# A change to a kernel

A Trainium2 kernel in raw Bass. Each change is traced through the code before it is run; then its result is given, and at the end why.

## The inputs

From the reference program:

~~~python
kernel_name = 'mk_seq_preln_d1_jaxref_r8_a8cc95'
~~~

The reference program's inputs, by name, type and shape:

~~~text
L0_attn_x: float32 [1, 2048, 256]
L0_attn_w_qkv: float32 [384, 256]
L0_attn_w_proj: float32 [256, 256]
L0_attn_q_gain: float32 [16]
L0_ffn_w_router: float32 [256, 8]
L0_ffn_w1: float32 [8, 256, 176]
L0_ffn_w2: float32 [8, 176, 256]
L0_ffn_w3: float32 [8, 256, 176]
L0_ffn_ws1: float32 [256, 352]
L0_ffn_ws2: float32 [352, 256]
L0_ffn_ws3: float32 [256, 352]
~~~

## The kernel

This version passes the check below. Parts that the changes do not touch are left out, as marked.

~~~python
from contextlib import ExitStack
import numpy as np
import concourse.bass as bass
from concourse import mybir
ALU = mybir.AluOpType
ACT = mybir.ActivationFunctionType
AX = mybir.AxisListType.X
F32 = mybir.dt.float32
F32R = mybir.dt.float32r
BF16 = mybir.dt.bfloat16
I32 = mybir.dt.int32
P = 128
T = 2048
D = 256
KD = D // P
NT = T // P
CH = 512
TPC = CH // P
NC = T // CH
NH, NKV, HD = 16, 4, 16
HPG = NH // NKV
# ... lines 22 to 27 left out
E, F, FS = 8, 176, 352
# ... lines 29 to 32 left out
TILES = (2 * T - E) // P + E
NYO = 4
SPARE = TILES - 2 * T // P
ROWS = E * T + SPARE * P
PADS = 15
ID, WEIGHT = D, D + 1
ROW = D + 2
RMS_EPS = 1.1920929e-07
LN_EPS = 1e-05
SCALE = HD ** -0.5
SMALL_STEPS = 11
EXP_LOW, EXP_HIGH = -80.0, 70.0
NPB = 4
NSB = 3
LAG = 2
UNITS = [(j, kt) for j in range(NC) for kt in range(TPC * (j + 1))]
NU = len(UNITS)
LAST_OF = [max(u for u, (c, _) in enumerate(UNITS) if c == j) for j in range(NC)]
ROUNDS = NC
QKD = (HS + 1) * HD
HI, LO = 0, 1
Q_PARTS, K_PARTS = (HI, LO, HI), (HI, HI, LO)
MOVES = 2 * len(Q_PARTS) + len(K_PARTS)
K_BY_ACT = 2
PIECES = [("shared", k) for k in range(KD)] + [("shared down",)]
PIECES += [("up", w, k, half) for w in range(2) for k in range(KD) for half in range(2)]
PIECES += [("down", h, pair) for h in range(2) for pair in range(E // 2)]
SHARED_PIECES, EARLY_PIECES, POOL_PIECES = KD + 1, 9, 15
PIECE_COLS = 3 * D
NST = 2
RES_AFTER = {4: 1, 7: 2, 8: 3}
CONSTS = 24
NXG = 8
NEXT_ROUNDS = {26 + 2 * r: [("round", 1, r)] for r in range(ROUNDS)}
FIRST_GROUP = {
    0: [("round", 0, 1)], 4: [("out", 0, 0)], 8: [("round", 0, 2)], 12: [("out", 0, 1)], 16: [("round", 0, 3)],
    24: [("out", 0, 2)], **{30 + 2 * r: [("round", 1, r)] for r in range(ROUNDS)}, NU - 1: [("weights",)],
}
MID_GROUP = {1: [("out", 1, 3)], 4: [("out", 0, 0)], 12: [("out", 0, 1)], 24: [("out", 0, 2)], **NEXT_ROUNDS}
LAST_GROUP = {
    1: [("out", 1, 3)], 4: [("out", 0, 0)], 5: [("step", 0, 0)], 6: [("step", 1, 0)], 8: [("step", 2, 0)],
    9: [("step", 3, 0)], 12: [("out", 0, 1)], 14: [("step", 4, 0)], 15: [("step", 5, 0)], 16: [("step", 0, 1)],
    17: [("step", 1, 1)], 18: [("step", 6, 0)], 19: [("step", 2, 1)], 20: [("step", 3, 1)], 22: [("step", 7, 0)],
    24: [("out", 0, 2)], 26: [("step", 4, 1)], 27: [("step", 5, 1)], 28: [("step", 0, 2)], 29: [("step", 1, 2)],
    30: [("step", 6, 1)], 31: [("step", 2, 2)], 32: [("step", 3, 2)], 34: [("step", 7, 1)], 37: [("step", 4, 2)],
}
STEPS = 8
AFTER = {
    (0, 0): [("out", 0, 3), ("step", 5, 2)], (1, 0): [("step", 6, 2), ("step", 0, 3), ("step", 1, 3)],
    (2, 0): [("step", 2, 3)], (2, 1): [("step", 3, 3)], (3, 0): [("step", 7, 2)],
    (5, 0): [("step", 4, 3), ("step", 5, 3)], (6, 0): [("step", 6, 3)], (7, 1): [("step", 7, 3)],
}
def uses(schedule):
    return sum(len(v) for v in schedule.values())
X_FIRST = 1
X_MID = X_FIRST + uses(FIRST_GROUP)
X_LAST = X_MID + (NKV - 2) * uses(MID_GROUP)
def round_use(g, c):
    if g == 0 and c == 0:
        return 1
    schedule, base = (FIRST_GROUP, X_FIRST) if g < 2 else (MID_GROUP, X_MID + (g - 2) * uses(MID_GROUP))
    before = [v for u in sorted(schedule) for v in schedule[u]]
    return base + before.index(("round", min(g, 1), c)) + 1
def moved(g, c):
    return 16 * (MOVES + (2 if c == 0 else 0)) * (g + 1) - (16 * len(K_PARTS) if c < K_BY_ACT else 0)
ORDER = [v for u in sorted(LAST_GROUP) for v in LAST_GROUP[u]] + [v for u in sorted(AFTER) for v in AFTER[u]]
LATE_PIECE_AT = {1: 9, 2: 10, 3: 11, 4: 12, 5: 13, 6: 14, 8: 15, 9: 16, 11: 17, 12: 18}
EXP_AT = {19: 0, 31: 1}
EXP_AFTER = {1: 2, 6: 3}
LOW_PIECES = {3: range(0, 3), 11: range(3, 5), 23: range(5, EARLY_PIECES)}
def shared_rows(m):
    return P if m < SH - 1 else FS - (SH - 1) * P
def first_col(u):
    j, kt = UNITS[u]
    return max(0, kt - TPC * j) * P
def on_diagonal(u):
    j, kt = UNITS[u]
    return kt >= TPC * j
def build(nc, x, w_qkv, w_proj, q_gain, w_router, w1, w2, w3, ws1, ws2, ws3, rope_cos, rope_sin, out):
    x_t = x.rearrange("a (t p) d -> (a p) t d", p=P)
    out_t = out.rearrange("a (t p) d -> (a p) t d", p=P)
    with ExitStack() as ctx:
        def sb(name, shape, dt, where=ctx):
            return where.enter_context(nc.sbuf_tensor(name, shape, dt))
        def sem(name):
            return ctx.enter_context(nc.semaphore(name))
        ident = sb("ident", [P, P], F32)
        ident_b = sb("ident_b", [P, P], BF16)
        below = sb("below", [P, E, E], F32)
# ... lines 122 to 124 left out
        levels = sb("levels", [P, NT], F32)
# ... lines 126 to 130 left out
        stats = sb("stats", [P, NT, 6], F32)
        y_scale = sb("y_scale", [P, NT], F32)
# ... lines 133 to 137 left out
        ints = sb("ints", [P, TILES], I32)
        slots = sb("slots", [P, 2, 2, TPC], I32)
# ... lines 140 to 142 left out
        tile_e = sb("tile_e", [P, TILES], I32)
        tile_r = sb("tile_r", [P, TILES], I32)
        mv = sb("mv", [P, NT, 2], F32)
        sm = sb("sm", [P, 5, NT * HS], F32)
        x_aff = sb("x_aff", [P, 2, NT], F32)
        y_sb = sb("y_sb", [P, NT, D], F32)
        v_sb = sb("v_sb", [P, NT, VW], F32)
# ... lines 150 to 153 left out
        qk = sb("qk", [P, 2, PAIRS + 1, T], F32R, attn)
# ... lines 155 to 181 left out
        yo = sb("yo", [P, NYO, D], F32, moe)
        moe.close()
        xs_of = [xs_0, xs_1, xs_0, xs_3]
        sb("hold_parity", [P, (PAIRS + 1) * T], F32)
        prep = ExitStack()
        qkv = sb("qkv", [P, NT, QKV], F32, prep)
        over = ExitStack()
        x_sb = sb("x_sb", [P, NT, D], F32, over)
        over.close()
        qT = sb("qT", [P, 2, T], F32R, prep)
        wk_a = sb("wk_a", [P, NT, HS, HD], F32, prep)
        wk_b = sb("wk_b", [P, NT, HS + 1, HD], F32, prep)
        wk_c = sb("wk_c", [P, NT, HS, HD], F32, prep)
        part1 = sb("part1", [P, QKV * D // P], BF16, prep)
        part2 = sb("part2", [P, QKV * D // P + QKV * D // P // GROUP], BF16, prep)
        xT_hi = sb("xT_hi", [P, 2, KD, CH], F32R, prep)
        xT_lo = sb("xT_lo", [P, 2, KD, CH], F32R, prep)
        tern = sb("tern", [P, 2, 3, D], BF16, prep)
        wload = sb("wload", [P, 2, 3, D], F32, prep)
        wb_proj = sb("wb_proj", [P, 2 * D], BF16, prep)
        cos_sb = sb("cos_sb", [P, NT, HD], F32, prep)
        sin_sb = sb("sin_sb", [P, NT, HD], F32, prep)
        gain = sb("gain", [P, NH], F32, prep)
        shift = sb("shift", [P, NH], F32, prep)
        small_w = sb("small_w", [P, 3, NH], F32, prep)
        shift_rows = sb("shift_rows", [P, NH, HD], F32, prep)
        shT = sb("shT", [P, 2, P], F32R, prep)
        wqT = sb("wqT", [P, KD, QKV], F32R, prep)
        pads = sb("pads", [P, 1, ROW], F32, prep)
        pad_ids = sb("pad_ids", [P, ROWS // P, 1], I32, prep)
        prep.close()
        over_x2 = ExitStack()
        yfin = sb("yfin", [P, NC, 2, TPC, D], F32, over_x2)
        over_x2.close()
        x2T = sb("x2T", [P, NC, 2, KD, CH], F32R)
        w13_hi = sb("w13_hi", [P, KD, E, UP], F32R)
        w13_lo = sb("w13_lo", [P, KD, E, UP], F32R)
        ws_hi = sb("ws_hi", [P, KD, 2, FS], F32R)
        ws_lo = sb("ws_lo", [P, KD, 2, FS], F32R)
        ws2_hi = sb("ws2_hi", [P, SH, D], F32R)
        ws2_lo = sb("ws2_lo", [P, SH, D], F32R)
        stage = sb("stage", [P, NST, PIECE_COLS], F32)
        x2T_hi, x2T_lo = ([x2T[:, NC - 1 - j, h] for j in range(NC)] for h in range(2))
        ps = ctx.enter_context(nc.psum_tensor("ps", [P, 8, CH], F32))
        O_BANK, X_BANK = 6, 7
        xb = ps[:, X_BANK, :].bitcast(BF16)
        ld_w = [sem("ld_w_qkv"), sem("ld_w_proj")]
        ld_x = [sem(f"ld_x{c}") for c in range(NC)]
        ld_small = sem("ld_small")
        ld_stage = [sem(f"ld_stage{i}") for i in range(NST)]
        ld_res = sem("ld_res")
        st_out = sem("st_out")
        consts = sem("consts")
        small_done = sem("small_done")
        pool_passed = sem("pool_passed")
        dve_passed = sem("dve_passed")
        vseq = sem("vseq")
        wb_ready = sem("wb_ready")
        sign_ready = sem("sign_ready")
# ... lines 241 to 248 left out
        qkv_psum = sem("qkv_psum")
        qkv_ready = sem("qkv_ready")
        rot_ready = sem("rot_ready")
        shift_psum = sem("shift_psum")
        shift_ready = sem("shift_ready")
        ones_ready = sem("ones_ready")
        hi_taken = sem("hi_taken")
        ld_qk = [sem(f"ld_qk{c}") for c in range(NC)]
        ld_first_k = [sem(f"ld_first_k{c}") for c in range(K_BY_ACT)]
        x_full = sem("x_full")
        x_free = sem("x_free")
        v_ready = sem("v_ready")
        s_ready = sem("s_ready")
        exp_done = sem("exp_done")
        mask_done = sem("mask_done")
        pv_done = sem("pv_done")
        o_copied = sem("o_copied")
        piece_hi = sem("piece_hi")
        piece_done = sem("piece_done")
        yT_hi_ready = sem("yT_hi_ready")
        x2_ready = sem("x2_ready")
        x2T_hi_ready = sem("x2T_hi_ready")
        logit_ready = sem("logit_ready")
        score_ready = sem("score_ready")
        sel_ready = sem("sel_ready")
        slots_ready = sem("slots_ready")
        ids_ready = sem("ids_ready")
        zeroed = sem("zeroed")
        copied_pool = sem("copied_pool")
        copied_act = sem("copied_act")
        padded = sem("padded")
        sent = [sem(f"sent{j}") for j in range(NC)]
        h1_ready = sem("h1_ready")
        h3_ready = sem("h3_ready")
        sil_ready = sem("sil_ready")
        hid_ready = sem("hid_ready")
        hid_hi_ready = sem("hid_hi_ready")
        hid_lo_ready = sem("hid_lo_ready")
        down_done = sem("down_done")
        evicted = sem("evicted")
        rows_ready = sem("rows_ready")
        experts_ready = sem("experts_ready")
        ld_xg = [sem(f"ld_xg{i}") for i in range(NXG)]
        xt_psum = sem("xt_psum")
        xt_hi_ready = sem("xt_hi_ready")
        xt_lo_ready = sem("xt_lo_ready")
        up_psum = sem("up_psum")
        sil2_ready = sem("sil2_ready")
        hid2_ready = sem("hid2_ready")
        ht_psum = sem("ht_psum")
        ht_hi_ready = sem("ht_hi_ready")
        ht_lo_ready = sem("ht_lo_ready")
        y_psum = sem("y_psum")
        yl_ready = sem("yl_ready")
        yo_ready = sem("yo_ready")
        landed = [sem(f"landed{i}") for i in range(NYO)]
        ld_fin = [sem(f"ld_fin{c}") for c in range(NC)]
        fin_ready = sem("fin_ready")
        rows_d = nc.dram_tensor("rows_by_expert", (ROWS, ROW), F32, kind="Internal").ap()
        pair_d = nc.dram_tensor("pair_out", (2 * T + ROWS, D), F32, kind="Internal").ap()
        qk_f, qT_f, shT_f = (t[:].bitcast(F32) for t in (qk, qT, shT))
        def move_q(queue, g, c, hf, want, done):
            cs = slice(c * CH, (c + 1) * CH)
            for n, part in enumerate(Q_PARTS):
                if part == want:
                    queue.dma_start(qk_f[n:P:4, (g + 1) % 2, hf, cs],
                                    qT_f[2 * HD * hf:2 * HD * (hf + 1), part, cs]).then_inc(done, 16)
        def move_k(queue, g, c, want, done):
            cs = slice(c * CH, (c + 1) * CH)
            for n, part in enumerate(K_PARTS):
                if part == want:
                    queue.dma_start(qk_f[n:P:4, (g + 1) % 2, PAIRS, cs], qT_f[HPG * HD:QKD, part, cs]).then_inc(done, 16)
        def step_use(n, j):
            return X_LAST + ORDER.index(("step", n, j)) + 1
        def bank_of(use):
            after_attention = use - X_LAST - len(ORDER) + uses(AFTER)
            return O_BANK if after_attention > 1 and after_attention % 2 == 0 else X_BANK
        def line(ap):
            return ap.rearrange("p t h d -> p (t h d)")
        def weight_parts(n, size):
            wb = (part1[:], wb_proj[:])[n]
            mag = (line(wk_a[:]), wload[:, 0, :, :].rearrange("p r d -> p (r d)"))[n]
            sign = wload[:, n, :, :].rearrange("p r d -> p (r d)")
            return wb[:, 0:size], mag[:, 0:size], sign[:, 0:size]
        def piece_parts(n):
            buf = stage[:, n % NST, :]
            kind, *at = PIECES[n]
            if kind == "shared":
                k, = at
                return [(buf[:, 0:2 * FS].rearrange("p (w f) -> p w f", w=2), ws_hi[:, k], ws_lo[:, k])]
            if kind == "shared down":
# ... lines 340 to 342 left out
            if kind == "up":
# ... lines 344 to 355 left out
        def _(sp):
            sp.dma_start(x_sb[:, 0:TPC, :], x_t[:, 0:TPC, :]).then_inc(ld_x[0], 16)
            sp.dma_start(wload[:, 0, :, :], w_qkv.rearrange("(r p) d -> p r d", p=P)).then_inc(ld_w[0], 16)
            for c in range(1, NC):
                sp.dma_start(x_sb[:, TPC * c:TPC * (c + 1), :], x_t[:, TPC * c:TPC * (c + 1), :]).then_inc(ld_x[c], 16)
            sp.dma_start(gain[:], q_gain.partition_broadcast(P)).then_inc(ld_small, 16)
            sp.dma_start(wr_f[:], w_router.rearrange("(k p) e -> p k e", p=P)).then_inc(ld_small, 16)
            sp.dma_start(cos_sb[:], rope_cos.rearrange("(t p) d -> p t d", p=P)).then_inc(ld_small, 16)
            sp.dma_start(sin_sb[:], rope_sin.rearrange("(t p) d -> p t d", p=P)).then_inc(ld_small, 16)
            sp.dma_start(wload[:, 1, 0:2, :], w_proj.rearrange("(r p) d -> p r d", p=P)).then_inc(ld_w[1], 16)
            def move_shifts(g):
                for hf in range(2):
                    half, row = divmod((2 * g + hf) * 2 * HD, P)
                    sp.dma_start(qk_f[3:P:4, (g + 1) % 2, hf, :].rearrange("p (a c) -> p a c", c=P),
                                 shT_f[row:row + 2 * HD, half, :].unsqueeze(1).broadcast_to([2 * HD, T // P, P])
                                 ).then_inc(ld_qk[0], 16)
            def move(g, c):
                if g == 0 and c == 0:
                    move_shifts(g)
                for want, ready, at in ((HI, hi_taken, NC * g + c + 1), (LO, x_free, round_use(g, c))):
                    sp.wait_ge(ready, at)
                    for hf in range(2):
                        move_q(sp, g, c, hf, want, ld_qk[c])
                    if g > 0 or c >= K_BY_ACT:
                        move_k(sp, g, c, want, ld_qk[c])
                if g > 0 and c == 0:
                    move_shifts(g)
            def clear_rows(b0, b1):
                for b in range(b0, b1):
                    sp.dma_start(rows_d[b * PADS * P:(b + 1) * PADS * P, :].rearrange("(k p) c -> p k c", p=P),
                                 pads[:].broadcast_to([P, PADS, ROW])).then_inc(zeroed, 16)
            blocks = ROWS // (PADS * P)
            sp.wait_ge(ones_ready, 2)
            sp.wait_ge(shift_ready, 1)
            for c in range(NC):
                move(0, c)
            sp.wait_ge(consts, CONSTS)
            clear_rows(0, 3)
            for c in range(NC):
                move(1, c)
            sp.wait_ge(s_ready, 2 * NU)
            clear_rows(3, blocks)
            for c in range(NC):
                move(2, c)
            sp.wait_ge(zeroed, 16 * blocks)
            for b in range(blocks):
                sp.dma_start(rows_d[b * PADS * P:(b + 1) * PADS * P, ID:ID + 1].rearrange("(k p) c -> p k c", p=P),
                             pad_ids[:, b * PADS:(b + 1) * PADS, :].bitcast(F32),
                             allow_slow_non_contiguous=True).then_inc(padded, 16)
            for c in range(NC):
                move(3, c)
            sp.wait_ge(s_ready, 2 * NU * (NKV - 1))
            sp.dma_start(res[:], x_t[:, 0:TPC, :]).then_inc(ld_res, 16)
            sp.wait_ge(x_free, X_LAST)
            for c in range(NC):
                sp.wait_ge(ld_qk[c], moved(NKV - 1, c))
            for n, (kind, *at) in enumerate(PIECES):
                if n >= NST:
                    sp.wait_ge(piece_done, n - NST + 1)
                buf, done = stage[:, n % NST, :], ld_stage[n % NST]
                if kind == "shared":
                    k, = at
                    for w, src in enumerate((ws1, ws3)):
                        sp.dma_start(buf[:, w * FS:(w + 1) * FS], src[k * P:(k + 1) * P, :]).then_inc(done, 16)
                elif kind == "shared down":
                    for m in range(SH):
                        r = shared_rows(m)
                        sp.dma_start(buf[0:r, m * D:(m + 1) * D], ws2[m * P:m * P + r, :]).then_inc(done, 16)
                elif kind == "up":
                    w, k, half = at
                    sp.dma_start(buf[:, 0:E // 2 * F].rearrange("p (e f) -> p e f", f=F),
                                 (w1, w3)[w][half * E // 2:(half + 1) * E // 2, k * P:(k + 1) * P, :].rearrange(
                                     "e d f -> d e f")).then_inc(done, 16)
                else:
                    h, pair = at
                    sp.dma_start(buf[0:FH, 0:2 * D].rearrange("p (e d) -> p e d", d=D),
                                 w2[2 * pair:2 * pair + 2, h * FH:(h + 1) * FH, :].rearrange("e f d -> f e d")
                                 ).then_inc(done, 16)
                if n in RES_AFTER:
                    j = RES_AFTER[n]
                    sp.wait_ge(x_free, step_use(3, j - 1))
                    sp.dma_start(res[:], x_t[:, j * TPC:(j + 1) * TPC, :]).then_inc(ld_res, 16)
            sp.wait_ge(rows_ready, 1)
            for j in range(NC):
                sp.wait_ge(sent[j], 16 * 2 * TPC)
            for i in range(TILES):
                row = nc.sync.value_load(tile_r[0:1, i:i + 1], min_val=0, max_val=ROWS - P)
                if i >= NXG:
                    last_use = i - NXG
                    sp.wait_ge(landed[last_use % NYO], 16 * (last_use // NYO + 1))
                sp.dma_start(xg[:, i % NXG, :], rows_d[bass.ds(row, P), :]).then_inc(ld_xg[i % NXG], 16)
            for b in range(NYO):
                sp.wait_ge(landed[b], 16 * len(range(b, TILES, NYO)))
            for c in range(NC):
                for w in range(2):
                    sp.dma_start(yfin[:, c, w], pair_d[w * T + c * CH:w * T + (c + 1) * CH, :].rearrange(
                        "(t p) d -> p t d", p=P)).then_inc(ld_fin[c], 16)
            for c in range(NC):
                sp.wait_ge(fin_ready, c + 1)
                sp.dma_start(out_t[:, c * TPC:(c + 1) * TPC, :], y_sb[:, c * TPC:(c + 1) * TPC, :]).then_inc(st_out, 16)
            sp.wait_ge(st_out, 16 * NC)
        @block.gpsimd
        def _(pool):
            nc.gpsimd.memset(ident[:], 0.0).then_inc(consts, 1)
            nc.gpsimd.memset(ident_b[:], 0.0).then_inc(consts, 1)
            for t in (below, upto, before_b, ones_b):
                nc.gpsimd.memset(t[:], 1.0).then_inc(consts, 1)
            for t in (v_sb, sel_b, pads, shift_rows):
                nc.gpsimd.memset(t[:], 0.0).then_inc(consts, 1)
            pool.wait_ge(consts, 10)
            nc.gpsimd.memset(v_sb[:, :, HD:HD + 1], 1.0).then_inc(consts, 1)
            for t in (ident, ident_b):
                nc.gpsimd.affine_select(out=t[:], in_=t[:], compare_op=ALU.not_equal, fill=1.0, base=0,
                                        pattern=[[-1, P]], channel_multiplier=1).then_inc(consts, 1)
            for t, keep in ((below, ALU.is_gt), (upto, ALU.is_ge)):
                nc.gpsimd.affine_select(out=t[:], in_=t[:], compare_op=keep, fill=0.0, base=0,
                                        pattern=[[1, E], [-1, E]], channel_multiplier=0).then_inc(consts, 1)
            nc.gpsimd.affine_select(out=before_b[:], in_=before_b[:], compare_op=ALU.is_gt, fill=0.0, base=0,
                                    pattern=[[1, P]], channel_multiplier=-1).then_inc(consts, 1)
            numbered = 16
            nc.gpsimd.iota(pad_ids[:, :, 0], pattern=[[P, ROWS // P]], base=2 * T, channel_multiplier=1).then_inc(consts, 1)
            for to, n, step in ((levels[:], NT, P), (numbers[:], TILES, 1), (bases[:], E, T)):
                nc.gpsimd.iota(ints[:, 0:n], pattern=[[step, n]], base=0, channel_multiplier=0).then_inc(consts, 1)
                pool.wait_ge(consts, numbered + 2)
                nc.gpsimd.tensor_copy(to, ints[:, 0:n]).then_inc(consts, 1)
                pool.wait_ge(consts, numbered + 3)
                numbered += 2
            assert numbered == CONSTS - 2
            nc.gpsimd.tensor_copy(reach[:], bases[:]).then_inc(consts, 1)
            pool.wait_ge(ld_small, 64)
            steps = {"n": 0}
            def small(ins):
                steps["n"] += 1
                ins.then_inc(small_done, 1)
                pool.wait_ge(small_done, steps["n"])
            G = nc.gpsimd
            bound, minus, over = small_w[:, 0, :], small_w[:, 1, :], small_w[:, 2, :]
            small(G.tensor_scalar(bound, gain[:], float(HD), 0.0, ALU.mult, ALU.max))
            small(G.tensor_scalar(minus, gain[:], -float(HD), 0.0, ALU.mult, ALU.max))
            small(G.tensor_tensor(bound, bound, minus, ALU.add))
            small(G.tensor_scalar(over, bound, -2.0, (EXP_HIGH - EXP_LOW) / SCALE, ALU.mult, ALU.add))
            small(G.tensor_scalar(over, over, 0.0, -1.0, ALU.max, ALU.mult))
            small(G.tensor_scalar(over, over, EXP_HIGH / SCALE, 0.0, ALU.add, ALU.max))
            small(G.tensor_tensor(shift[:], over, bound, ALU.subtract))
            small(G.tensor_copy(shift_rows[:, :, 0].bitcast(F32R), shift[:]))
            small(G.tensor_tensor(shift_rows[:, :, 1], shift[:], shift_rows[:, :, 0], ALU.subtract))
            small(G.tensor_copy(wr[:, :, 0, :], wr_f[:]))
            small(G.tensor_tensor(wr[:, :, 1, :], wr_f[:], wr[:, :, 0, :].bitcast(F32), ALU.subtract))
            assert steps["n"] == SMALL_STEPS
            for par in range(2):
# ... lines 506 to 511 left out
                ins.then_inc(xn_ready, 1)
            def mask(g, u):
                pool.wait_ge(exp_done, NSB + 2 * NU * g + 2 * (u + 1))
                pool.sem_inc(pool_passed, 1)
                c0 = first_col(u)
                t = prob[:, u % NPB, :, c0:c0 + P]
                nc.gpsimd.affine_select(out=t, in_=t, compare_op=ALU.is_ge, fill=0.0, base=0,
                                        pattern=[[0, HPG], [1, P]], channel_multiplier=-1).then_inc(mask_done, 1)
            def low_piece(n):
                pool.wait_ge(piece_hi, n + 1)
                for src, hi, lo in piece_parts(n):
                    ins = nc.gpsimd.tensor_tensor(lo, src, hi.bitcast(F32), ALU.subtract)
                ins.then_inc(piece_done, 1)
            with pool.Fori(0, NKV - 1) as g:
                for u in range(NU):
                    if on_diagonal(u):
                        mask(g, u)
            def number_rows(j):
                if j == 2:
                    pool.wait_ge(sent[0], 16 * 2 * TPC)
                if j == 0:
                    pool.wait_ge(x_full, step_use(0, 0))
                nc.gpsimd.iota(xs_of[j][:, :, :, ID].bitcast(I32), pattern=[[T, 2], [P, TPC]], base=j * CH,
                               channel_multiplier=1).then_inc(ids_ready, 1)
            def second_copy(j):
                pool.wait_ge(x2_ready, j + 1)
                nc.gpsimd.tensor_copy(xs_of[j][:, 1, :, 0:D], xs_of[j][:, 0, :, 0:D]).then_inc(copied_pool, 1)
            def send_rows(j, part):
                if part == 0:
                    pool.wait_ge(padded, 16 * (ROWS // (PADS * P)))
                    pool.wait_ge(ids_ready, j + 1)
                    if j < 2:
                        pool.wait_ge(copied_pool, j + 1)
                    else:
                        pool.wait_ge(copied_act, j - 1)
                    pool.wait_ge(slots_ready, j + 1)
                for t in range(2 * part, 2 * part + 2):
                    for w in range(2):
                        nc.gpsimd.indirect_dma_start(
                            out=rows_d, out_offset=bass.IndirectOffsetOnAxis(ap=slots[:, j % 2, w, t:t + 1], axis=0),
                            in_=xs_of[j][:, w, t, :], in_offset=None).then_inc(sent[j], 16)
            for u in range(NU):
                if on_diagonal(u):
                    mask(NKV - 1, u)
                for n in LOW_PIECES.get(u, ()):
                    if n == 5:
                        send_rows(0, 0)
                        send_rows(0, 1)
                        second_copy(1)
                    if n == 4:
                        second_copy(0)
                    low_piece(n)
                if u == 8:
                    number_rows(0)
                    number_rows(1)
            number_rows(2)
            number_rows(3)
            send_rows(1, 0)
            send_rows(1, 1)
# ... lines 571 to 602 left out
            for i in range(TILES):
                pool.wait_ge(yo_ready, i + 1)
                nc.gpsimd.indirect_dma_start(
                    out=pair_d, out_offset=bass.IndirectOffsetOnAxis(ap=xg[:, i % NXG, ID:ID + 1].bitcast(I32), axis=0),
                    in_=yo[:, i % NYO, :], in_offset=None).then_inc(landed[i % NYO], 16)
        @block.scalar
        def _(act):
# ... lines 610 to 649 left out
            def exps(g, u):
                c0 = first_col(u)
                for hf in range(2):
                    n = 2 * u + hf
                    act.wait_ge(s_ready, 2 * NU * g + n + 1)
                    if hf == 0:
                        act.wait_ge(pv_done, NU * g + u + 1)
# ... lines 657 to 674 left out
            def steps(events):
                for kind, *args in events:
                    if kind == "step" and args[0] in (0, 1, 4, 5):
                        high_part(*args)
            for u in range(NU):
# ... lines 680 to 682 left out
            with act.Fori(1, NKV - 1) as g:
                for u in range(NU):
                    exps(g, u)
            for u in range(NU):
# ... lines 687 to 701 left out
            act.wait_ge(pv_done, NPB + NU * NKV)
# ... lines 703 to 749 left out
        def _(dve):
            chain = {"n": 0, "base": 0}
            def link(ins):
                chain["n"] += 1
                ins.then_inc(vseq, 1)
                dve.wait_ge(vseq, chain["base"] + chain["n"])
            def looped(turn, per_turn):
                chain["before"] = chain["base"] + chain["n"]
                chain["base"], chain["n"] = chain["before"] + turn * per_turn, 0
            def loop_ends(turns, per_turn):
                assert chain["n"] == per_turn, (chain["n"], per_turn)
                chain["base"], chain["n"] = chain["before"] + turns * per_turn, 0
            V = nc.vector
            def rsqrt(n, src, mult, eps):
                a, i, y, t = (sm[:, q, 0:n] for q in (0, 1, 3, 2))
                link(V.tensor_scalar(a, src, mult, eps, ALU.mult, ALU.add))
                link(V.tensor_single_scalar(i.bitcast(I32), a.bitcast(I32), 1, ALU.logical_shift_right))
                link(V.tensor_scalar(y.bitcast(I32), i.bitcast(I32), -1.0, float(0x5f3759df), ALU.mult, ALU.add))
# ... lines 768 to 843 left out
            def scale_qk(g, t0, t1):
                nt, n = t1 - t0, (t1 - t0) * HS
                q, k = columns_qk(g, t0, t1)
                b = wk_b[:, t0:t1]
                rs = rsqrt(n, sm[:, 4, 0:n], 1.0 / HD, RMS_EPS).rearrange("p (t h) -> p t h", h=HS)
                gq = gain[:, bass.ds(g * HPG, HPG)].unsqueeze(1).broadcast_to([P, nt, HPG])
                link(V.tensor_tensor(rs[:, :, 0:HPG], rs[:, :, 0:HPG], gq, ALU.mult))
                V.tensor_tensor(b[:, :, 0:HPG, :], q, rs[:, :, 0:HPG].unsqueeze(3).broadcast_to([P, nt, HPG, HD]),
                                ALU.mult)
                link(V.tensor_tensor(b[:, :, HPG, :], k, rs[:, :, HPG:HS].broadcast_to([P, nt, HD]), ALU.mult))
            def norm_qk(g, t0, t1):
                squares_qk(g, t0, t1)
                scale_qk(g, t0, t1)
            def rotate(t0, t1):
                nt = t1 - t0
                a, b, c = wk_a[:, t0:t1], wk_b[:, t0:t1], wk_c[:, t0:t1]
                flat = lambda ap: ap.rearrange("p t h d -> p t (h d)")
                cos = cos_sb[:, t0:t1].unsqueeze(2).broadcast_to([P, nt, HS, HD])
                V.tensor_tensor(a, b[:, :, 0:HS], cos, ALU.mult)
                for to, frm in ((0, half), (half, 0)):
                    sin = sin_sb[:, t0:t1, to:to + half].unsqueeze(2).broadcast_to([P, nt, HS, half])
                    ins = V.tensor_tensor(c[:, :, :, to:to + half], b[:, :, 0:HS, frm:frm + half], sin, ALU.mult)
                link(ins)
                V.tensor_tensor(flat(b[:, :, 0:HPG]), flat(a[:, :, 0:HPG]), flat(c[:, :, 0:HPG]), ALU.add)
                twice = lambda ap: ap[:, :, HPG, :].unsqueeze(2).broadcast_to([P, nt, 2, HD])
                link(V.tensor_tensor(b[:, :, HPG:, :], twice(a), twice(c), ALU.add))
                dve.sem_inc(rot_ready, 1)
            xuse = {"base": 0, "n": 0}
            def next_use():
                xuse["n"] += 1
                dve.wait_ge(x_full, xuse["base"] + xuse["n"])
            def take_round(g, c):
                next_use()
                if not (isinstance(g, int) and g == 0):
                    dve.wait_ge(ld_qk[c], moved(g - 1, c))
                    if c < K_BY_ACT:
                        dve.wait_ge(ld_first_k[c], 16 * len(K_PARTS))
                hi, lo = (qT[0:QKD, part, c * CH:(c + 1) * CH] for part in range(2))
                link(V.tensor_copy(hi, ps[0:QKD, X_BANK, :]))
                dve.sem_inc(hi_taken, 1)
                V.tensor_tensor(lo, ps[0:QKD, X_BANK, :], hi.bitcast(F32), ALU.subtract).then_inc(x_free, 1)
            def values(g):
                dve.wait_ge(pv_done, NPB + NU * g)
                V.tensor_copy(v_sb[:, :, 0:HD], qkv[:, :, bass.ds(g * HD + (NH + NKV) * HD, HD)]
                              ).then_inc(v_ready, 1)
            def copy_output(g, j):
                dve.wait_ge(pv_done, NPB + NU * g + LAST_OF[j] + 1)
                V.tensor_copy(o_sb[:], ps[:, O_BANK, :]).then_inc(o_copied, 1)
            def take_output(g, j):
                next_use()
                o = ps[:, X_BANK, :].rearrange("p (t h d) -> p t h d", t=TPC, h=HPG)
                link(V.reciprocal(rec[:], o[:, :, :, HD]))
                for t in range(TPC):
                    ins = V.tensor_tensor(
                        y_sb[:, TPC * j + t, bass.ds(g * HPG * HD, HPG * HD)].rearrange("p (h d) -> p h d", d=HD),
                        o[:, t, :, 0:HD], rec[:, t, :].unsqueeze(2).broadcast_to([P, HPG, HD]), ALU.mult)
                ins.then_inc(x_free, 1)
            def output(g, j):
                copy_output(g, j)
                take_output(g, j)
            dve.wait_ge(consts, CONSTS)
            dve.wait_ge(ld_small, 64)
            dve.wait_ge(shift_psum, 1)
            V.tensor_copy(shT[:], ps[:, X_BANK, 0:2 * P].rearrange("p (a c) -> p a c", c=P)).then_inc(shift_ready, 1)
            dve.wait_ge(qkv_ready, TPC)
            norm_qk(0, 0, TPC)
            rotate(0, TPC)
            low_part_x(1)
            take_round(0, 0)
            low_part_x(2)
            round_weights(1, D // P)
            dve.wait_ge(qkv_ready, 2 * TPC)
            squares_qk(0, TPC, 2 * TPC)
            low_part_x(3)
            scale_qk(0, TPC, 2 * TPC)
            dve.wait_ge(qkv_ready, NT)
            values(0)
            rotate(TPC, 2 * TPC)
            squares_qk(0, 2 * TPC, NT)
            for c in range(1, NC):
                take_round(0, c)
                if c == 1:
                    copy_output(0, 0)
                    scale_qk(0, 2 * TPC, NT)
                    take_output(0, 0)
                if c == 2:
                    output(0, 1)
                if c < NC - 1:
                    rotate(TPC * (c + 1), TPC * (c + 2))
            norm_qk(1, 0, NT)
            output(0, NC - 2)
            rotate(0, NT)
            group_scales(1, D // P)
            ternary(1, D // P)
            for c in range(NC):
                take_round(1, c)
            copy_output(0, NC - 1)
            values(1)
            next_use()
            V.tensor_copy(wpT[:].rearrange("p k c -> p (k c)"), xb[:, 0:KD * D]).then_inc(x_free, 1)
            assert xuse["n"] == X_MID, xuse
            PER_GROUP = 26
            with dve.Fori(1, NKV - 1) as g:
                looped(g - 1, PER_GROUP)
                xuse["base"], xuse["n"] = X_MID + (g - 1) * uses(MID_GROUP), 0
                take_output(g - 1, NC - 1)
                output(g, 0)
                norm_qk(g + 1, 0, NT)
                output(g, 1)
                rotate(0, NT)
                output(g, 2)
                for c in range(NC):
                    take_round(g + 1, c)
                copy_output(g, NC - 1)
                values(g + 1)
                assert xuse["n"] == uses(MID_GROUP)
                loop_ends(NKV - 2, PER_GROUP)
            xuse["base"], xuse["n"] = X_LAST, 0
# ... lines 962 to 983 left out
            def next_bank():
                next_use()
                return bank_of(xuse["base"] + xuse["n"])
# ... lines 987 to 1056 left out
            def list_tiles():
                count, tiles, back = tl[:, 0], tl[:, 1], tl[:, 2]
                wide = cmp_[:].rearrange("p a t e f -> p (a t e f)")
                over = wide[:, 0:E * NT].rearrange("p (e k) -> p e k", k=NT)
                link(V.tensor_tensor(count, reach[:], bases[:], ALU.subtract))
                link(V.tensor_tensor(over, count.unsqueeze(2).broadcast_to([P, E, NT]),
                                     levels[:].unsqueeze(1).broadcast_to([P, E, NT]), ALU.is_gt))
                link(V.tensor_reduce(tiles, over, AX, ALU.add))
                prefix = wide[:, 0:E * E].rearrange("p (e f) -> p e f", f=E)
                V.tensor_scalar(back, tiles, -float(P), float(T), ALU.mult, ALU.add)
# ... lines 1067 to 1096 left out
            take_output(g - 1, NC - 1)
            high_piece(0)
            high_piece(1)
            output(g, 0)
# ... lines 1101 to 1109 left out
            output(g, 1)
# ... lines 1111 to 1124 left out
            copy_output(g, 2)
            row_stats(1, LN)
            take_output(g, 2)
# ... lines 1128 to 1145 left out
            copy_output(g, 3)
            take_output(g, 3)
# ... lines 1148 to 1185 left out
            assert X_LAST + len(ORDER) == xuse["base"] + xuse["n"]
# ... lines 1187 to 1226 left out
        def _(pe):
# ... lines 1228 to 1231 left out
            pe.wait_ge(consts, CONSTS)
# ... lines 1233 to 1264 left out
            xuse = {"base": 0, "n": 0}
            def next_use():
                pe.wait_ge(x_free, xuse["base"] + xuse["n"])
                xuse["n"] += 1
            def turn_round(c, parts):
                pe.wait_ge(rot_ready, parts)
                if isinstance(xuse["base"], int) and xuse["base"] + xuse["n"] == 0:
                    pe.wait_ge(shift_ready, 1)
                    xuse["n"] += 1
                else:
                    next_use()
                for t in range(TPC):
                    ins = nc.tensor.transpose(ps[0:QKD, X_BANK, t * P:(t + 1) * P],
                                              wk_b[:, TPC * c + t, :, :].rearrange("p h d -> p (h d)"), ident[:])
                ins.then_inc(x_full, 1)
# ... lines 1280 to 1290 left out
            turn_round(0, 1)
# ... lines 1292 to 1295 left out
            pe.wait_ge(qkv_ready, NT)
            def scores(g, u, par):
                j, kt = UNITS[u]
                c0 = first_col(u)
                for hf in range(2):
                    n = 2 * u + hf
                    prev = n - NSB if n >= NSB else [q - 2 * NU for q in range(2 * NU) if q % NSB == n][-1]
                    pe.wait_ge(exp_done, NSB + 2 * NU * g + prev + 1)
                    if hf == 0 and kt == 0:
                        pe.wait_ge(ld_qk[j], moved(g, j))
                        if g == 0 and j < K_BY_ACT:
                            pe.wait_ge(ld_first_k[j], 16 * len(K_PARTS))
                    for h in range(2):
                        rows = slice(SLOT * h, SLOT * (h + 1))
                        ins = M(ps[:, 2 * (n % NSB) + h, c0:CH], qk[rows, par, PAIRS, kt * P:(kt + 1) * P],
                                qk[rows, par, hf, j * CH + c0:(j + 1) * CH], start=True, stop=True,
                                tile_position=(SLOT * h, 0))
                    ins.then_inc(s_ready, 1)
            diagonal = [u for u in range(NU) if on_diagonal(u)]
            def times_values(g, u):
# ... lines 1316 to 1323 left out
                else:
                    pe.wait_ge(exp_done, NSB + 2 * NU * g + 2 * (u + 1))
# ... lines 1326 to 1340 left out
            def step(n, j):
# ... lines 1342 to 1344 left out
                assert use == xuse["base"] + xuse["n"]
# ... lines 1346 to 1350 left out
                elif n in (2, 3):
# ... lines 1352 to 1362 left out
                elif n in (4, 5):
                    pe.wait_ge(x2_ready, j + 1)
                    turn_half(bank, xs_of[j][:, 0, :, 0:D], n - 4)
                elif n == 6:
# ... lines 1367 to 1374 left out
                                i += 1
                    ins.then_inc(x_full, 1)
                else:
                    pe.wait_ge(sel_ready, j + 1)
                    M(ps[:, bank, 0:(TPC + 1) * E], before_b[:], sel_b[:].rearrange("p t e -> p (t e)"), start=True,
                      stop=False, skip_group_check=True)
                    for t in range(TPC):
                        n_after = TPC - t
                        ins = M(ps[:, bank, (t + 1) * E:(TPC + 1) * E].rearrange("p (t e) -> p t e", e=E), ones_b[:],
                                sel_b[:, t, :].unsqueeze(1).broadcast_to([P, n_after, E]), start=False,
                                stop=(t == TPC - 1), skip_group_check=True)
                    ins.then_inc(x_full, 1)
            def exchange(g, schedule, q, parts_next):
                for kind, *args in schedule.get(q, ()):
                    if kind == "out":
                        turn_output(g - args[0], args[1])
                    elif kind == "round" and args[0] == 1:
                        turn_round(args[1], parts_next)
                    elif kind == "round":
                        turn_round(args[1], 1 + args[1])
                    elif kind == "weights":
                        pe.wait_ge(tern_ready, 2)
                        next_use()
                        turn_ternary(1, D // P).then_inc(x_full, 1)
                    else:
                        step(*args)
            def attend(g, schedule, following, parts_next=None):
                for q in range(NU):
                    u = q + LAG
                    if u < NU:
                        scores(g, u, (g + 1) % 2)
                    elif following:
                        scores(g + 1, u - NU, g % 2)
                    times_values(g, q)
                    exchange(g, schedule, q, parts_next)
            for u in range(LAG):
                scores(0, u, 1)
            attend(0, FIRST_GROUP, True, NC + 1)
            assert xuse["n"] == X_MID
            for g in range(1, NKV - 1):
                xuse["base"], xuse["n"] = X_MID + (g - 1) * uses(MID_GROUP), 0
                attend(g, MID_GROUP, True, NC + 1 + g)
                assert xuse["n"] == uses(MID_GROUP)
            xuse["base"], xuse["n"] = X_LAST, 0
            attend(NKV - 1, LAST_GROUP, False)
            assert xuse["n"] == uses(LAST_GROUP)
            def up(n):
                j, m = divmod(n, SH)
                r = shared_rows(m)
                if m == 0:
                    pe.wait_ge(x2T_hi_ready, 2 * j + 2)
                    pe.wait_ge(x_free, step_use(5, j))
                for w, done, free in ((0, h1_ready, sil_ready), (1, h3_ready, hid_ready)):
                    if n >= 2:
                        pe.wait_ge(free, n - 1)
                    i = 0
                    for k in range(KD):
                        for wt, a in ((ws_hi, x2T_hi), (ws_hi, x2T_lo), (ws_lo, x2T_hi)):
                            ins = M(ps[0:r, 2 * w + n % 2, :], wt[:, k, w, m * P:m * P + r], a[j][:, k, :],
                                    start=(i == 0), stop=(i == 3 * KD - 1))
                            i += 1
                    ins.then_inc(done, 1)
            def down(n):
                j, m = divmod(n, SH)
                r = shared_rows(m)
                if m == 0 and j > 0:
# ... lines 1441 to 1453 left out
            def after(key):
                for kind, *args in AFTER.get(key, ()):
                    if kind == "out":
# ... lines 1457 to 1459 left out
            pe.wait_ge(exp_done, NSB + 2 * NU * NKV)
# ... lines 1461 to 1528 left out
def rope_tables():
    inv = (np.float32(1.0) / np.float32(10000.0) ** (np.arange(0, HD, 2, dtype=np.float32) / np.float32(HD)))
    angle = np.outer(np.arange(T, dtype=np.float32), inv.astype(np.float32)).astype(np.float32)
    c, s = np.cos(angle).astype(np.float32), np.sin(angle).astype(np.float32)
    return np.concatenate([c, c], 1), np.concatenate([s, -s], 1)
def kernel(**inputs):
# ... lines 1535 to 1538 left out
    def give(name, a):
        a = np.ascontiguousarray(a)
        arrays[f"in_{name}"] = a
        args[name] = nc.dram_tensor(f"in_{name}", a.shape, mybir.dt.from_np(a.dtype), kind="ExternalInput").ap()
# ... lines 1543 to 1547 left out
    args["out"] = nc.dram_tensor("out", (1, T, D), F32, kind="ExternalOutput").ap()
# ... lines 1549 to 1551 left out
~~~

## The check

Each version is built for the chip and then run in the instruction-level simulator with its race detector on. The run must end, and the outputs must be finite and agree with the reference within bounds. A version can fail by a data race, a semaphore race, a deadlock, NaN or inf, wrong values, a read of memory that it has not written, or a refusal by the build. The simulator fills memory that was never written with NaN and refuses most reads of bytes that still belong to an earlier tile.

## Change 1, to the kernel above

~~~diff
--- before.py
+++ after.py
@@ -208,7 +208,6 @@
         shT = sb("shT", [P, 2, P], F32R, prep)
         wqT = sb("wqT", [P, KD, QKV], F32R, prep)
         pads = sb("pads", [P, 1, ROW], F32, prep)
-        pad_ids = sb("pad_ids", [P, ROWS // P, 1], I32, prep)
         prep.close()
         over_x2 = ExitStack()
         yfin = sb("yfin", [P, NC, 2, TPC, D], F32, over_x2)
@@ -276,7 +275,6 @@
         zeroed = sem("zeroed")
         copied_pool = sem("copied_pool")
         copied_act = sem("copied_act")
-        padded = sem("padded")
         sent = [sem(f"sent{j}") for j in range(NC)]
         h1_ready = sem("h1_ready")
         h3_ready = sem("h3_ready")
@@ -305,7 +303,7 @@
         ld_fin = [sem(f"ld_fin{c}") for c in range(NC)]
         fin_ready = sem("fin_ready")
         rows_d = nc.dram_tensor("rows_by_expert", (ROWS, ROW), F32, kind="Internal").ap()
-        pair_d = nc.dram_tensor("pair_out", (2 * T + ROWS, D), F32, kind="Internal").ap()
+        pair_d = nc.dram_tensor("pair_out", (2 * T + P, D), F32, kind="Internal").ap()
         qk_f, qT_f, shT_f = (t[:].bitcast(F32) for t in (qk, qT, shT))
         def move_q(queue, g, c, hf, want, done):
             cs = slice(c * CH, (c + 1) * CH)
@@ -397,11 +395,6 @@
             clear_rows(3, blocks)
             for c in range(NC):
                 move(2, c)
-            sp.wait_ge(zeroed, 16 * blocks)
-            for b in range(blocks):
-                sp.dma_start(rows_d[b * PADS * P:(b + 1) * PADS * P, ID:ID + 1].rearrange("(k p) c -> p k c", p=P),
-                             pad_ids[:, b * PADS:(b + 1) * PADS, :].bitcast(F32),
-                             allow_slow_non_contiguous=True).then_inc(padded, 16)
             for c in range(NC):
                 move(3, c)
             sp.wait_ge(s_ready, 2 * NU * (NKV - 1))
@@ -473,7 +466,7 @@
             nc.gpsimd.affine_select(out=before_b[:], in_=before_b[:], compare_op=ALU.is_gt, fill=0.0, base=0,
                                     pattern=[[1, P]], channel_multiplier=-1).then_inc(consts, 1)
             numbered = 16
-            nc.gpsimd.iota(pad_ids[:, :, 0], pattern=[[P, ROWS // P]], base=2 * T, channel_multiplier=1).then_inc(consts, 1)
+            nc.gpsimd.iota(pads[:, :, ID].bitcast(I32), pattern=[[0, 1]], base=2 * T, channel_multiplier=1).then_inc(consts, 1)
             for to, n, step in ((levels[:], NT, P), (numbers[:], TILES, 1), (bases[:], E, T)):
                 nc.gpsimd.iota(ints[:, 0:n], pattern=[[step, n]], base=0, channel_multiplier=0).then_inc(consts, 1)
                 pool.wait_ge(consts, numbered + 2)
@@ -538,7 +531,7 @@
                 nc.gpsimd.tensor_copy(xs_of[j][:, 1, :, 0:D], xs_of[j][:, 0, :, 0:D]).then_inc(copied_pool, 1)
             def send_rows(j, part):
                 if part == 0:
-                    pool.wait_ge(padded, 16 * (ROWS // (PADS * P)))
+                    pool.wait_ge(zeroed, 16 * (ROWS // (PADS * P)))
                     pool.wait_ge(ids_ready, j + 1)
                     if j < 2:
                         pool.wait_ge(copied_pool, j + 1)
~~~

### Trace

1. The hunks in order:
   - `pad_ids` leaves the `prep` SBUF region.
   - The semaphore `padded` goes.
   - `pair_d` shrinks from 2T+ROWS rows to 2T+P.
   - SP loses `sp.wait_ge(zeroed, 16 * blocks)` and the loop that wrote column ID of `rows_d` from `pad_ids`.
   - The Pool iota now writes `pads[:, :, ID]` with pattern `[[0, 1]]`, base 2T, multiplier 1.
   - `send_rows` waits on `zeroed` instead of `padded`.

2. Constants: TILES = (4096-8)//128 + 8 = 39. SPARE = 39-32 = 7. ROWS = 16384 + 896 = 17280. A block is 15*128 = 1920 rows, so there are 9 blocks. The old `pair_d` had 4096+17280 = 21376 rows and the new one has 4096+128 = 4224.

3. Is the new iota ordered after the memset of `pads`? The memset is among the first ten increments, and `pool.wait_ge(consts, 10)` stands before the iota. The count is unchanged, as one `then_inc(consts, 1)` replaces another, so `numbered = 16` and `CONSTS` still fit. SP passes `sp.wait_ge(consts, CONSTS)` before `clear_rows(0, 3)`. `pads[:, :, ID]` is [128,1] of 4-byte elements, and the int32 view is the form that `number_rows` already uses on `xs_of`. Legal and ordered.

4. Does the ID reach every row? `clear_rows` copies `pads` with a broadcast over k to rows b*1920 + k*128 + p, whole ROW width. So row r gets ID 2T + (r mod 128). It is a DMA without a cast, so the bits survive. All 17280 rows are covered by 9 blocks.

5. Does `send_rows` wait for enough? `zeroed` receives 9*16 = 144 in total, and the wait is for 144, which is the maximum. No partial count can meet it. The increments come from SP after `s_ready` reaches 2*NU, well before the last group, and no cycle runs back from `send_rows`. The clears therefore land before the indirect row writes, so a pad cannot overwrite a real row.

6. Which ordering left with the removed SP wait? The bytes of `pads` are reused after `prep.close()`. By the printed shapes `pads` lies near the end of `prep`, about where `ws2_lo` and `stage` are placed; HS, UP, SH and GROUP are left out, so the exact offsets are not fixed. The clears read `pads`. The `stage` loads come later on SP, after `ld_qk[c]` waits for moves issued behind the clears on that same queue. The Trainium skill's DMA page says that, on one engine's queue, a later descriptor's completion means an earlier one has finished reading, though not writing. Each move covers 32 partitions (`n:P:4`) against 32 source rows, so it spreads over 16 engines. The hazard here is a read by the clears against a later write, and those completions cover it on the chip; whether the detector credits this is not settled by the print. The removed `pad_ids` reads had only the same kind of order before the `stage` loads, because only Pool waited on `padded`. This stays a minor doubt.

7. Bounds of the final scatter: `out=pair_d` with offsets `xg[:, i % NXG, ID:ID + 1]`. Real ids run from 0 to 4095 (iota pattern `[[T, 2], [P, TPC]]` plus j*CH plus partition). Pad ids run from 4096 to 4223. All are below 4224.

8. Are the offsets unique inside one scatter? A tile reads `rows_d[bass.ds(row, P), :]`. The lines forming `tile_r` are left out in part, but expert bases are multiples of T and tiles are 128 rows, so starts that are multiples of 128 are expected. Pad ids within one tile are then 2T+p, each different.

9. Are they unique between scatters? Previously the ID was 2T + row, distinct for each of the 17280 rows. Now the pad row at position p of every tile has 2T+p. Take two tiles of spare rows, say i = 37 and 38 where both are unused: both write `pair_d` rows 4096..4223, all 128. Partial last tiles of two experts collide as well, for instance at p = 127 whenever neither is full.

10. What orders two such scatters? Pool's loop is `pool.wait_ge(yo_ready, i + 1)` and then the indirect DMA with `.then_inc(landed[i % NYO], 16)`. Nothing printed there waits on `landed` of tile i-1. The slot of `yo` is reused after four tiles, so a wait on `landed` in the left-out producer could order i after i-4. SP waits on `landed` for tile i-NXG when it loads tile i, eight back. Neither orders tile 38 after 37, nor 37 after 36.

11. Does one Pool queue order the writes? The DMA page says two DMAs through the same engine are not ordered as to writes and that nothing orders them across the 16 engines; a completion wait is needed. So two scatters can write the same DRAM bytes at once. The removed code itself set a wait on `zeroed` between two writes of `rows_d` from one SP queue, which agrees with that rule.

12. Must colliding tiles be close? The tiles needed are the sum of ceil(count/128) over 8 experts, at most 39. The mean for uneven counts is about 32 + 4 = 36, which leaves some three wholly unused tiles, normally listed last and adjacent. Even without them, eight partial tiles among 39 often stand fewer than four apart. Unordered colliding pairs are thus nearly certain with ordinary routing.

13. Would values suffer? `yfin` reads only `pair_d` rows w*T + c*CH onward up to 2T, so pad rows are never read. Wrong values are not expected; the fault is two unordered writes to one DRAM range.

14. Could the detector miss it? The old scatters wrote one tensor in parallel and passed, so indirect writes are either tracked by real addresses or left untracked. With real addresses, the shared pad rows are reported.

15. Forecast: initialisation, counts, bounds and the `zeroed` wait hold. The first failure expected is a write-write race on `pair_d` rows 2T..2T+127 between scatters of neighbouring tiles. The chance of a pass rests on indirect writes not being checked by address.

Verdict before the run: it fails with a data race (chance of passing: 25 in 100).

### Result

The version failed with a data race.

~~~text
RaceCondition: Single-core race (core 0)
WRITE(pair_out) without proper synchronization with prior op WRITE(pair_out) that updates landed0 to 160, but this WRITE only waited on landed0 >= 144. Both are SDMA packets (numbered per (queue, engine) ring, over the whole run, in the order their producers registered them): prior is packet #68 on SWDGE queue 0 (qPoolDynamic) engine 0; current is packet #69 on SWDGE queue 0 (qPoolDynamic) engine 0: same ring (engine 0), but no packet from #68 up to (not including) #69 carries DMB or WB, and a bit on the later packet itself orders nothing before it. Remedy: DMB or WB on the earlier packet (or  [cut]
Prior Instruction I-1455 :  PL DMACopy out=[dt.float32@pair_out_set:[[256, 4224], [1, 256]]] in=[dt.float32@yo_set:[[1024, 128], [1, 256]], dt.int32@xg_set+1288:[[2064, 128], [1, 1]], R[Pool_last_index_1453]] queue=qPoolDynamic mode=Copy oob_is_err=True cce_op=AluOpType.bypass single_packet=False ant_dge_precooked=False  update:S[landed0]+=16
Current Instruction I-1459 :  PL DMACopy out=[dt.float32@pair_out_set:[[256, 4224], [1, 256]]] in=[dt.float32@yo_set+256:[[1024, 128], [1, 256]], dt.int32@xg_set+1546:[[2064, 128], [1, 1]], R[Pool_last_index_1457]] queue=qPoolDynamic mode=Copy oob_is_err=True cce_op=AluOpType.bypass single_packet=False ant_dge_precooked=False  update:S[landed1]+=16
~~~

## Trying a fix

Steps 9 to 11 found it. `landed0` reaching 160 is the scatter of tile 36; the prior packet. The current one, tile 37, counts on `landed1` and had waited only for 144, tile 32. A repair must order each scatter after its predecessor's landing.

~~~diff
--- before.py
+++ after.py
@@ -596,4 +596,6 @@
             for i in range(TILES):
                 pool.wait_ge(yo_ready, i + 1)
+                if i > 0:
+                    pool.wait_ge(landed[(i - 1) % NYO], 16 * ((i - 1) // NYO + 1))
                 nc.gpsimd.indirect_dma_start(
                     out=pair_d, out_offset=bass.IndirectOffsetOnAxis(ap=xg[:, i % NXG, ID:ID + 1].bitcast(I32), axis=0),
~~~

Pool now waits for the full count of tile i-1 before it issues tile i, so by induction every earlier write to the shared pad rows has landed. The awaited increment comes from Pool's own earlier DMA, so no cycle arises, and the next increment of that semaphore is issued after the wait. Scatters can no longer overlap. The reuse of the bytes of `pads` remains a small doubt, though the run had already passed those writes. Chance of passing: 92 in 100.

The patched version passed the check.

The run confirms that ordering the scatters is enough, in the simulator; the patch was not run on a chip. It cures the fault by a real completion wait, with the shared pad ids and the smaller `pair_d` kept. It adds more order than needed: a scatter of a tile without pads waits too. The sentence above that a repair must order each scatter after its predecessor's landing is therefore too strong: scatters that share no row need no order, so ids kept distinct between scatters in flight, as in the first kernel, would also do. All overlap between the scatters of neighbouring tiles is given up.

## Why change 1 failed

The deciding rule comes from the Trainium skill's DMA page: consecutive writes on one ring are not ordered, so writes to the same bytes need more than the shared ring, such as a wait on the earlier DMA's completion semaphore. Before the change, `pad_ids` gave row r of `rows_d` the id 2T + r, so scatters in flight together never shared a row of `pair_d`.

On a chip the writes really are unordered, but `yfin` reads only `pair_d` rows below 2T, so the contested rows are never read. By the code only the checker objects; not run on a chip.

The trace in hindsight. Steps 9 to 11 decided it, and step 10 even names the reported pair. One sentence of step 5 is false: not all `zeroed` increments come after `s_ready` reaches 2*NU, since `clear_rows(0, 3)` stands before that wait, so 48 of the 144 can come earlier; nothing rests on it. The results bear on step 14: the scatters are tracked by the addresses they hit, since both reported instructions list the whole 4224-row range, while the first kernel, whose ids were distinct, passes. The message also supports step 10's guess, resting on left-out lines, that tile i follows tile i-4. Step 12's estimate of 36 used tiles remains a guess; the message does not say whether the two tiles were unused or partly filled. Step 6's doubt about the reuse of `pads` is answered for the check: the patched version leaves out SP's wait on `zeroed`, as the change does, and passes.

To carry over. When the destination ids of scatters that run without waiting on each other are folded into a smaller dump area, check that ids stay distinct between scatters in flight as well as within one, even where the rows are never read.
